# Last embedding step of the audio tower: PSUM bank assignment for the second half of layer 1, and the order of tensor-engine work in pipeline slot 3

A Trainium2 kernel in raw Bass, reviewed for correctness before it was run.

## The reference

~~~python
import numpy as np
import jax
import jax.numpy as jnp
def _softmax(x, axis=-1):
    return jax.nn.softmax(x, axis=axis)
def _gelu(x):
    return jax.nn.gelu(x, approximate=True)
def _silu(x):
    return jax.nn.silu(x)
def _sigmoid(x):
    return jax.nn.sigmoid(x)
def _layernorm(x, axis=-1, eps=1e-05):
    m = jnp.mean(x, axis=axis, keepdims=True)
    v = jnp.var(x, axis=axis, keepdims=True)
    return (x - m) / jnp.sqrt(v + eps)
def _scatter_add(tgt, idx, src, axis=0):
    return tgt.at[idx].add(src)
def _segment_sum(src, seg, n):
    return jax.ops.segment_sum(src, seg, n)
kernel_name = 'mk_audio_tower_d2_tok_audfeat1024_r4_10583d'
def setup_inputs(seed: int=0):
    np.random.seed(seed)
    _w = jnp.asarray
    def _rec_inputs():
        import jax
        import jax.numpy as jnp
        _rk = jax.random.key(seed)
        x = 7.22013e-05 + 1.00017 * jax.random.normal(jax.random.fold_in(_rk, 1), (64, 64, 256), jnp.float32)
        return x
    x = _rec_inputs()
    def _L0_tok_setup():
        import jax, jax.numpy as jnp
        import numpy as np
        PATCH_LEN = 16
        STRIDE = 8
        D_MODEL = 256
        def _patchify(x):
            B, V, T = x.shape
            pad = jnp.broadcast_to(x[:, :, -1:], (B, V, STRIDE))
            xp = jnp.concatenate([x, pad], axis=-1)
            L = (T + STRIDE - PATCH_LEN) // STRIDE + 1
            idx = jnp.arange(L)[:, None] * STRIDE + jnp.arange(PATCH_LEN)[None, :]
            patches = xp[:, :, idx]
            patches = jnp.transpose(patches, (0, 2, 1, 3))
            return patches.reshape(B, L, V * PATCH_LEN)
        key = jax.random.key(seed)
        k0, k1, k2, k3, k4 = jax.random.split(key, 5)
        B, V, T = (32, 64, 1024)
        c_in = V * PATCH_LEN
        x = jax.random.normal(k0, (B, V, T), dtype=jnp.float32)
        s1 = 1.0 / np.sqrt(c_in)
        s2 = 1.0 / np.sqrt(D_MODEL)
        W1 = jax.random.uniform(k1, (c_in, D_MODEL), jnp.float32, -s1, s1)
        b1 = jax.random.uniform(k2, (D_MODEL,), jnp.float32, -s1, s1)
        W2 = jax.random.uniform(k3, (D_MODEL, D_MODEL), jnp.float32, -s2, s2)
        b2 = jax.random.uniform(k4, (D_MODEL,), jnp.float32, -s2, s2)
        return {'x': x, 'W1': W1, 'b1': b1, 'W2': W2, 'b2': b2}
    _L0_tok_all = _L0_tok_setup()
    _L0_tok_in = {k: v for k, v in _L0_tok_all.items() if k in ('W1', 'b1', 'W2', 'b2')}
    del _L0_tok_all
    def _L0_attn_setup():
        import jax, jax.numpy as jnp
        import numpy as np
        B, S, H, NH = (2, 512, 256, 16)
        HD = H // NH
        SCALE = HD ** (-0.5)
        EPS = 1e-05
        def _weight_quant(w):
            scale = 1.0 / jnp.clip(jnp.mean(jnp.abs(w)), 1e-05)
            wq = jnp.clip(jnp.round(w * scale), -1.0, 1.0) / scale
            return w + jax.lax.stop_gradient(wq - w)
        def _act_quant(x):
            scale = 127.0 / jnp.clip(jnp.max(jnp.abs(x), axis=-1, keepdims=True), 1e-05)
            y = jnp.clip(jnp.round(x * scale), -128.0, 127.0) / scale
            return x + jax.lax.stop_gradient(y - x)
        def _bitlinear(x, w):
            mu = jnp.mean(x, axis=(1, 2), keepdims=True)
            var = jnp.var(x, axis=(1, 2), keepdims=True)
            x_norm = (x - mu) * jax.lax.rsqrt(var + EPS)
            return _act_quant(x_norm) @ _weight_quant(w).T
        key = jax.random.key(seed)
        kx, k1, k2, k3, k4 = jax.random.split(key, 5)
        x = jax.random.normal(kx, (B, S, H), dtype=jnp.float32)
        init = 0.02
        w_q = jax.random.normal(k1, (H, H), dtype=jnp.float32) * init
        w_k = jax.random.normal(k2, (H, H), dtype=jnp.float32) * init
        w_v = jax.random.normal(k3, (H, H), dtype=jnp.float32) * init
        w_o = jax.random.normal(k4, (H, H), dtype=jnp.float32) * init
        return {'x': x, 'w_q': w_q, 'w_k': w_k, 'w_v': w_v, 'w_o': w_o}
    _L0_attn_all = _L0_attn_setup()
    _L0_attn_in = {k: v for k, v in _L0_attn_all.items() if k in ('w_q', 'w_k', 'w_v', 'w_o')}
    del _L0_attn_all
    def _L0_ffn_setup():
        import jax, jax.numpy as jnp
        import numpy as np
        EXPERT_NUM = 8
        CAPACITY = 100
        key = jax.random.key(seed)
        k1, k2, k3 = jax.random.split(key, 3)
        B, S, H, E = (8, 512, 256, EXPERT_NUM)
        x = jax.random.normal(k1, (B, S, H), dtype=jnp.float32)
        w_gate = jax.random.normal(k2, (H, E), dtype=jnp.float32) * 0.02
        w_expert = jax.random.normal(k3, (H, H), dtype=jnp.float32) * 0.02
        b_expert = jnp.zeros((H,), dtype=jnp.float32)
        return {'x': x, 'w_gate': w_gate, 'w_expert': w_expert, 'b_expert': b_expert}
    _L0_ffn_all = _L0_ffn_setup()
    _L0_ffn_in = {k: v for k, v in _L0_ffn_all.items() if k in ('w_gate', 'w_expert', 'b_expert')}
    del _L0_ffn_all
    def _L1_attn_setup():
        import jax, jax.numpy as jnp
        import numpy as np
        B, L, D = (2, 2048, 256)
        key = jax.random.key(seed)
        ks = jax.random.split(key, 6)
        x = jax.random.normal(ks[0], (B, L, D), dtype=jnp.float32)
        mag = jnp.abs(jax.random.normal(ks[1], (D,), dtype=jnp.float32))
        ang = (2.0 * np.pi * jnp.arange(D) / D).astype(jnp.float32)
        phazor_real = mag * jnp.cos(ang)
        phazor_imag = mag * jnp.sin(ang)
        phazor_init_real = jax.random.normal(ks[2], (D,), dtype=jnp.float32)
        phazor_init_imag = jax.random.normal(ks[3], (D,), dtype=jnp.float32)
        last_conv_real = jax.random.normal(ks[4], (D,), dtype=jnp.float32)
        last_conv_imag = jax.random.normal(ks[5], (D,), dtype=jnp.float32)
        return {'x': x, 'phazor_real': phazor_real, 'phazor_imag': phazor_imag, 'phazor_init_real': phazor_init_real, 'phazor_init_imag': phazor_init_imag, 'last_conv_real': last_conv_real, 'last_conv_imag': last_conv_imag}
    _L1_attn_all = _L1_attn_setup()
    _L1_attn_in = {k: v for k, v in _L1_attn_all.items() if k in ('phazor_real', 'phazor_imag', 'phazor_init_real', 'phazor_init_imag', 'last_conv_real', 'last_conv_imag')}
    del _L1_attn_all
    def _L1_ffn_setup():
        import jax, jax.numpy as jnp
        import numpy as np
        E = 8
        TOP_K = 2
        DIM = 256
        HID = 512
        key = jax.random.key(seed)
        k1, k2, k3, k4, k5 = jax.random.split(key, 5)
        s = 0.02
        x = jax.random.normal(k1, (2, 512, DIM), dtype=jnp.float32)
        Wg = jax.random.normal(k2, (DIM, E), dtype=jnp.float32) * s
        W1 = jax.random.normal(k3, (E, DIM, HID), dtype=jnp.float32) * s
        W2 = jax.random.normal(k4, (E, DIM, HID), dtype=jnp.float32) * s
        W3 = jax.random.normal(k5, (E, HID, DIM), dtype=jnp.float32) * s
        return {'x': x, 'Wg': Wg, 'W1': W1, 'W2': W2, 'W3': W3}
    _L1_ffn_all = _L1_ffn_setup()
    _L1_ffn_in = {k: v for k, v in _L1_ffn_all.items() if k in ('Wg', 'W1', 'W2', 'W3')}
    del _L1_ffn_all
    return {'x': x, 'L0_tok_W1': _L0_tok_in['W1'], 'L0_tok_b1': _L0_tok_in['b1'], 'L0_tok_W2': _L0_tok_in['W2'], 'L0_tok_b2': _L0_tok_in['b2'], 'L0_attn_w_q': _L0_attn_in['w_q'], 'L0_attn_w_k': _L0_attn_in['w_k'], 'L0_attn_w_v': _L0_attn_in['w_v'], 'L0_attn_w_o': _L0_attn_in['w_o'], 'L0_ffn_w_gate': _L0_ffn_in['w_gate'], 'L0_ffn_w_expert': _L0_ffn_in['w_expert'], 'L0_ffn_b_expert': _L0_ffn_in['b_expert'], 'L1_attn_phazor_real': _L1_attn_in['phazor_real'], 'L1_attn_phazor_imag': _L1_attn_in['phazor_imag'], 'L1_attn_phazor_init_real': _L1_attn_in['phazor_init_real'], 'L1_attn_phazor_init_imag': _L1_attn_in['phazor_init_imag'], 'L1_attn_last_conv_real': _L1_attn_in['last_conv_real'], 'L1_attn_last_conv_imag': _L1_attn_in['last_conv_imag'], 'L1_ffn_Wg': _L1_ffn_in['Wg'], 'L1_ffn_W1': _L1_ffn_in['W1'], 'L1_ffn_W2': _L1_ffn_in['W2'], 'L1_ffn_W3': _L1_ffn_in['W3']}
def reference(x, L0_tok_W1, L0_tok_b1, L0_tok_W2, L0_tok_b2, L0_attn_w_q, L0_attn_w_k, L0_attn_w_v, L0_attn_w_o, L0_ffn_w_gate, L0_ffn_w_expert, L0_ffn_b_expert, L1_attn_phazor_real, L1_attn_phazor_imag, L1_attn_phazor_init_real, L1_attn_phazor_init_imag, L1_attn_last_conv_real, L1_attn_last_conv_imag, L1_ffn_Wg, L1_ffn_W1, L1_ffn_W2, L1_ffn_W3):
    import jax
    import jax.numpy as jnp
    def _L0_tok_ref(x, W1, b1, W2, b2):
        import jax, jax.numpy as jnp
        import numpy as np
        PATCH_LEN = 16
        STRIDE = 8
        D_MODEL = 256
        def _patchify(x):
            B, V, T = x.shape
            pad = jnp.broadcast_to(x[:, :, -1:], (B, V, STRIDE))
            xp = jnp.concatenate([x, pad], axis=-1)
            L = (T + STRIDE - PATCH_LEN) // STRIDE + 1
            idx = jnp.arange(L)[:, None] * STRIDE + jnp.arange(PATCH_LEN)[None, :]
            patches = xp[:, :, idx]
            patches = jnp.transpose(patches, (0, 2, 1, 3))
            return patches.reshape(B, L, V * PATCH_LEN)
        p = _patchify(x)
        h = jax.nn.relu(jnp.einsum('blc,cd->bld', p, W1) + b1)
        out = jnp.einsum('bld,de->ble', h, W2) + b2
        return out
    def _L0_attn_ref(x, w_q, w_k, w_v, w_o):
        import jax, jax.numpy as jnp
        import numpy as np
        B, S, H, NH = (2, 512, 256, 16)
        HD = H // NH
        SCALE = HD ** (-0.5)
        EPS = 1e-05
        def _weight_quant(w):
            scale = 1.0 / jnp.clip(jnp.mean(jnp.abs(w)), 1e-05)
            wq = jnp.clip(jnp.round(w * scale), -1.0, 1.0) / scale
            return w + jax.lax.stop_gradient(wq - w)
        def _act_quant(x):
            scale = 127.0 / jnp.clip(jnp.max(jnp.abs(x), axis=-1, keepdims=True), 1e-05)
            y = jnp.clip(jnp.round(x * scale), -128.0, 127.0) / scale
            return x + jax.lax.stop_gradient(y - x)
        def _bitlinear(x, w):
            mu = jnp.mean(x, axis=(1, 2), keepdims=True)
            var = jnp.var(x, axis=(1, 2), keepdims=True)
            x_norm = (x - mu) * jax.lax.rsqrt(var + EPS)
            return _act_quant(x_norm) @ _weight_quant(w).T
        bsz, seq_len, hidden = x.shape
        q = _bitlinear(x, w_q).reshape(bsz, seq_len, NH, HD).transpose(0, 2, 1, 3)
        k = _bitlinear(x, w_k).reshape(bsz, seq_len, NH, HD).transpose(0, 2, 1, 3)
        v = _bitlinear(x, w_v).reshape(bsz, seq_len, NH, HD).transpose(0, 2, 1, 3)
        scores = jnp.einsum('bhqd,bhkd->bhqk', q, k) * SCALE
        attn = jax.nn.softmax(scores, axis=-1)
        out = jnp.einsum('bhqk,bhkd->bhqd', attn, v)
        out = out.transpose(0, 2, 1, 3).reshape(bsz, seq_len, hidden)
        return _bitlinear(out, w_o)
    def _L0_ffn_ref(x, w_gate, w_expert, b_expert):
        import jax, jax.numpy as jnp
        import numpy as np
        EXPERT_NUM = 8
        CAPACITY = 100
        B, S, H = x.shape
        E, C = (EXPERT_NUM, CAPACITY)
        hs = x.reshape(-1, H)
        logits = hs @ w_gate
        probs = jax.nn.softmax(logits, axis=1)
        best = jnp.argmax(probs, axis=1)
        mask = jax.nn.one_hot(best, E, dtype=jnp.int32)
        gate = jnp.sum(probs * mask.astype(probs.dtype), axis=1)
        locations = jnp.cumsum(mask, axis=0) - 1
        mask = mask * (locations < C).astype(jnp.int32)
        loc_sum = jnp.sum(locations * mask, axis=1)
        new_gates = gate[:, None] * mask.astype(probs.dtype)
        loc_oh = jax.nn.one_hot(loc_sum, C, dtype=probs.dtype)
        combine = new_gates[:, :, None] * loc_oh[:, None, :]
        dispatch = (combine != 0).astype(hs.dtype)
        dispatched = jnp.einsum('tec,th->ech', dispatch, hs).reshape(E * C, H)
        expert_out = dispatched @ w_expert + b_expert
        combined = combine.reshape(-1, E * C) @ expert_out
        return combined.reshape(B, S, H)
    def _L1_attn_ref(x, phazor_real, phazor_imag, phazor_init_real, phazor_init_imag, last_conv_real, last_conv_imag):
        import jax, jax.numpy as jnp
        import numpy as np
        B, L, D = (2, 2048, 256)
        b, length, dim = x.shape
        dtype = x.dtype
        ph = jnp.exp(-(phazor_real * phazor_real + phazor_imag * phazor_imag)) * jnp.exp(1j * jnp.arctan2(phazor_imag, phazor_real))
        prog = jnp.power(ph[None, :], jnp.arange(length)[:, None])
        pinit = phazor_init_real + 1j * phazor_init_imag
        filt = prog * pinit[None, :]
        filt_fft = jnp.fft.fft(filt, n=2 * length, axis=0)
        x_fft = jnp.fft.fft(x.astype(jnp.complex64), n=2 * length, axis=1)
        conv = jnp.fft.ifft(filt_fft[None, :, :] * x_fft, axis=1)[:, :length, :]
        last = (last_conv_real + 1j * last_conv_imag)[None, None, :]
        conv_with_past = conv + last * prog[None, :, :] * ph[None, None, :]
        return conv_with_past.real.astype(dtype)
    def _L1_ffn_ref(x, Wg, W1, W2, W3):
        import jax, jax.numpy as jnp
        import numpy as np
        E = 8
        TOP_K = 2
        DIM = 256
        HID = 512
        B, T, C = x.shape
        xf = x.reshape(-1, C)
        logits = xf @ Wg
        top_w, top_i = jax.lax.top_k(logits, TOP_K)
        top_w = jax.nn.softmax(top_w, axis=-1)
        one_hot = jax.nn.one_hot(top_i, E, dtype=xf.dtype)
        combine = jnp.einsum('nk,nke->ne', top_w, one_hot)
        h = jnp.einsum('nc,ech->enh', xf, W1)
        g = jnp.einsum('nc,ech->enh', xf, W2)
        y = jnp.einsum('enh,ehc->enc', jax.nn.silu(h) * g, W3)
        out = jnp.einsum('enc,ne->nc', y, combine)
        return out.reshape(B, T, C)
    h = _L0_tok_ref(x, L0_tok_W1, L0_tok_b1, L0_tok_W2, L0_tok_b2)
    h = h + _L0_attn_ref(_layernorm(h, axis=-1), L0_attn_w_q, L0_attn_w_k, L0_attn_w_v, L0_attn_w_o)
    h = h + _L0_ffn_ref(_layernorm(h, axis=-1), L0_ffn_w_gate, L0_ffn_w_expert, L0_ffn_b_expert)
    h = h + _L1_attn_ref(_layernorm(h, axis=-1), L1_attn_phazor_real, L1_attn_phazor_imag, L1_attn_phazor_init_real, L1_attn_phazor_init_imag, L1_attn_last_conv_real, L1_attn_last_conv_imag)
    h = h + _L1_ffn_ref(_layernorm(h, axis=-1), L1_ffn_Wg, L1_ffn_W1, L1_ffn_W2, L1_ffn_W3)
    return h
_drawn_inputs = setup_inputs
def setup_inputs(seed=0):
    import zlib
    import numpy as np
    out = dict(_drawn_inputs(seed))
    spreads = {'L0_ffn_b_expert': (0.0, 0.411)}
    factors = {'L0_attn_w_q': 4.425,
     'L0_attn_w_k': 4.028,
     'L1_ffn_Wg': 7.398,
     'L1_ffn_W1': 6.893,
     'L1_ffn_W2': 6.738,
     'L1_ffn_W3': 6.773}
    for name, (base, spread) in spreads.items():
        noise = np.random.default_rng([zlib.crc32(name.encode()), seed]).standard_normal(out[name].shape)
        drawn = base * np.exp(spread * noise) if base else spread * noise
        out[name] = jnp.asarray(drawn.astype(out[name].dtype))
    for name, factor in factors.items():
        out[name] = (out[name] * factor).astype(out[name].dtype)
    return out
~~~

## The kernel before

This version passed the check below.

Parts that the change does not touch are left out, as marked.

~~~python
from contextlib import ExitStack
import concourse.bass as bass
from concourse import mybir
F32 = mybir.dt.float32
BF16 = mybir.dt.bfloat16
I32 = mybir.dt.int32
ALU = mybir.AluOpType
ACT = mybir.ActivationFunctionType
AX = mybir.AxisListType.X
def audio_tower_kernel(
    nc, x, W1, b1, W2, b2, w_q, w_k, w_v, w_o, w_gate, w_expert, b_expert,
    ph_re, ph_im, pi_re, pi_im, lc_re, lc_im, Wg, M1, M2, M3, out,
):
    P = 128
    B, V, T_IN = x.shape
    DM = W1.shape[1]
    CH = DM // P
    STRIDE = 8
    L = T_IN // STRIDE
    NTOK = B * L
    TILES = NTOK // P
    TS = 4
    STEPS = TILES // TS
    SB = B // STEPS
    SN = TS * P
    BT = P // L
    NH = 16
    HD = DM // NH
    DBLK = DM // 32
    VW = HD + 1
    E = w_gate.shape[1]
    DE = DM + E
    CAPACITY = 100
    HID = M1.shape[2]
    HC = HID // P
    EPS = 1e-5
    MAGIC = 12582912.0
    SLOTS = (2 * NTOK + E * (P - 1)) // P
    EARLY = 2 * TS
    FIRST = TILES - TS
    FULL_EARLY, FULL = ((2 * n * P - E * (P - 1) + P - 1) // P for n in (EARLY, FIRST))
    MORE = FULL - FULL_EARLY
    REST = SLOTS - FULL
    WHOLE = REST - E
    MIXED = FULL + E
    FAR = float(P * 1024)
    assert L == 32 and BT == TS and HD == 16 and STEPS == 4 and SLOTS % 2 == 1 and FULL % 2 == 1
    xs = nc.dram_tensor("mixture_rows_in", [NTOK, DM], F32, kind="Internal").ap()
    acc = nc.dram_tensor("mixture_rows_out", [NTOK + P, DM], F32, kind="Internal").ap()
# ... lines 50 to 52 left out
    with ExitStack() as ctx:
        def sb(name, shape, dt=F32):
            return ctx.enter_context(nc.sbuf_tensor(name, shape, dt))
        def sem(name):
            return ctx.enter_context(nc.semaphore(name))
# ... lines 58 to 80 left out
        WT = sb("WT", [P, CH, 4, DM], BF16)
        WE = sb("WE", [P, CH, DE])
# ... lines 83 to 90 left out
        H = sb("H", [P, TILES, DM])
        EO = sb("EO", [P, TS, DE])
# ... lines 93 to 102 left out
        QT = sb("QT", [P, TS, DBLK, 32])
        KT = sb("KT", [P, TS, DBLK, 64])
        Eb = sb("Eb", [P, 2, NH, 32])
        PT = sb("PT", [P, 2, NH, 32])
        O = [sb(f"O{u}", [P, TS, DM]) for u in range(2)]
        N3 = sb("N3", [P, TS, DM])
        xT3 = sb("xT3", [P, CH * SN])[:]
        RT = sb("RT", [P, CH * SN])[:]
        X4 = [part(m, 0, TS * DM).rearrange("p (t d) -> p t d", t=TS) for m in (Eb, PT, x1, vtok)]
        VX_W = BT * TS * NH * VW
# ... lines 113 to 117 left out
        RH = 3
# ... lines 119 to 160 left out
        SR = SB1
# ... lines 162 to 166 left out
        CT = sb("CT", [P, CH, L + 1])
        ST = sb("ST", [P, CH, L + 1])
# ... lines 169 to 190 left out
        psum = ctx.enter_context(nc.psum_tensor("psum", [P, 8, 512], F32))
# ... lines 192 to 231 left out
        a_norm3, a_norm4, a_ternaryT, a_pad, a_hidden, a_xqT = (
            sem(n) for n in "a_norm3 a_norm4 a_ternaryT a_pad a_hidden a_xqT".split())
        a_qkv, a_exp, a_oqT, a_norm2T, a_norm3T, a_norm4T = (
            sem(n) for n in "a_qkv a_exp a_oqT a_norm2T a_norm3T a_norm4T".split())
# ... lines 236 to 250 left out
        def step_of(slot, lag):
            i = slot - lag
            return i if 0 <= i < STEPS else None
        LAGS = range(6)
        A_LAG, B_LAG, C_LAG, D_LAG, N_LAG, S_LAG = LAGS
        SLOTS_OF_STEPS = STEPS + C_LAG
        @block.sync
        def _(sp):
# ... lines 259 to 266 left out
            for s in range(2):
                sp.dma_start(W1s[64 * s:64 * s + 64], w1_v[s]).then_inc(d_w1, 16)
            for n, w in enumerate((w_q, w_k, w_v, w_o)):
                sp.dma_start(wraw[:, n, :].rearrange("p (c i) -> p c i", c=CH),
# ... lines 271 to 313 left out
        def _(pool):
# ... lines 315 to 317 left out
            for t, v in ((ident_b, 0.0), (ident, 0.0), (tri_b, 1.0), (batch_mean, 1.0 / L), (ones_e, 1.0),
                         (ones, 1.0), (ones_b, 1.0), (mhalf, -0.5), (mask2, 0.0), (zeros, 0.0)):
                gp.memset(t if t is zeros else t[:], v).then_inc(g_const, 1)
            gp.iota(rank_w[:], pattern=[[-1, E]], base=E, channel_multiplier=0,
                    allow_small_or_imprecise_dtypes=True).then_inc(g_const, 1)
# ... lines 323 to 367 left out
            for slot in range(SLOTS_OF_STEPS):
                iA, iB, iC, iD, iN, iS = (step_of(slot, lag) for lag in LAGS)
                if iA == 0:
                    pool.wait_ge(a_decay, 1)
                    gp.memset(RT, 0.0).then_inc(g_decay, 1)
# ... lines 373 to 410 left out
            def fetch(j):
# ... lines 412 to 421 left out
                wait(pool, p_slotT, j - 1)
                rows = xs[0:(EARLY if j < FULL_EARLY else FIRST) * P, :] if j < FULL else xs
                gp.indirect_dma_start(xrow[:, j % 2, :], None, rows,
                                      bass.IndirectOffsetOnAxis(ap=src_i[:, j:j + 1], axis=0)
                                      ).then_inc((d_fetch0, d_fetch1)[j % 2], 16)
            def deliver(j):
# ... lines 428 to 436 left out
                elif j < MIXED:
                    to = acc
                else:
                    to = out_rows
                if j == FULL:
# ... lines 442 to 447 left out
                wait(pool, d_deliver, 16 * j)
                gp.indirect_dma_start(to, bass.IndirectOffsetOnAxis(ap=(src_i if j < FULL else dst_i)[:, j:j + 1], axis=0),
                                      yrow[:, j % 4, :], None, compute_op=ALU.add).then_inc(d_deliver, 16)
            fetch(0)
# ... lines 452 to 466 left out
        def _(act):
# ... lines 468 to 481 left out
            for n, v in enumerate((ph_re, ph_im, pi_re, pi_im, lc_re, lc_im)):
                act.dma_start(vec[:, n, :], v.rearrange("(c p) -> p c", p=P),
                              allow_slow_non_contiguous=True).then_inc(d_vec, 16)
            act.dma_start(b1c[:], b1.rearrange("(c p) -> p c", p=P), allow_slow_non_contiguous=True).then_inc(d_b, 16)
            act.dma_start(biases[:, 0, :], b2.partition_broadcast(P)).then_inc(d_b, 16)
            act.dma_start(biases[:, 1, :], b_expert.partition_broadcast(P)).then_inc(d_b, 16)
# ... lines 488 to 497 left out
                act.wait_ge(v_gate_in, i + 1)
                a.activation(r0[:, 3], r0[:, 2], ACT.Exp).then_inc(a_gate, 1)
            def norm(S, i, rows, ready, signal):
                act.wait_ge(ready, i + 1)
                for t in range(TS):
                    a.activation(rows[:, t, :], H[:, TS * i + t, :], ACT.Identity, bias=S["am"][:, t:t + 1],
                                 scale=S["rstd"][:, t:t + 1]).then_inc(signal, 1)
            def att_columns(i):
                act.wait_ge(p_oqT, i + 1)
                wait(act, p_proj, TS * i)
                a.activation(oqT[:].rearrange("p c n -> p (c n)"), bank[3].bitcast(BF16), ACT.Copy).then_inc(a_oqT, 1)
            def att_quant(i):
                act.wait_ge(v_att_scale, i + 1)
                for t in range(TS):
                    r = a.activation(O[i % 2][:, t, :], O[i % 2][:, t, :], ACT.Copy, bias=MAGIC,
                                     scale=SD["s"][:, t:t + 1])
                r.then_inc(a_att_quant, 1)
            def norm2_rows(i):
                act.wait_ge(v_norm2, i + 1)
                for t in range(TS):
                    a.activation(O[i % 2][:, t, :], H[:, TS * i + t, :], ACT.Identity, bias=SD["am"][:, t:t + 1],
                                 scale=SD["rstd"][:, t:t + 1]).then_inc(a_norm2, 1)
            def norm2_columns(i):
                act.wait_ge(p_norm2T, i + 1)
                a.activation(xT.rearrange("p c n -> p (c n)"), banks(0), ACT.Copy).then_inc(a_norm2T, 1)
            def expert_rows(i, tiles=range(TS)):
                wait(act, v_ffn_added, i)
                for t in tiles:
                    act.wait_ge(p_expert, TS * i + t + 1)
                    a.activation(EO[:, t, :], bank[6 + t % 2][:, 0:DE], ACT.Copy).then_inc(a_expert, 1)
            def keys_masked(i):
                act.wait_ge(v_qk, i + 1)
                kT = ktok[:, 1, :].rearrange("p (t n k) -> p t n k", t=TS, n=DBLK)
                for h in range(2):
                    r = a.activation(KT[:, :, :, 32 * h:32 * (h + 1)], kT, ACT.Copy, scale=head_mask[:, h:h + 1])
                r.then_inc(a_k_masked, 1)
            for slot in range(SLOTS_OF_STEPS):
                iA, iB, iC, iD, iN, iS = (step_of(slot, lag) for lag in LAGS)
                together = iB is not None and iD is not None
                def hidden(c):
                    act.wait_ge(p_layer1, CH * iA + c + 1)
                    wait(act, p_layer2, TS * iA)
                    a.activation(h1T[:, c, :], bank[6 + c], ACT.Relu, bias=b1c[:, c:c + 1]).then_inc(a_hidden, 1)
                if iA is not None:
                    if iA + 1 < STEPS:
                        pad(iA + 1)
                    if iC is not None and not together:
                        exps(iC, range(0, 2))
                    hidden(0)
                    if iA == 0:
                        hidden(1)
                    if iA + 1 < STEPS:
                        sort_x(iA + 1)
                if iN is not None and not (iN <= 1):
                    gate_exp(iN)
                if together:
                    act.wait_ge(v_norm1_in, together_of(iB))
                    wait(act, p_expert, TS * done(slot - 1, D_LAG))
                    wait(act, v_xq_rows, iB)
                    for t in range(TS):
                        r = a.activation(x1[:, t, :], H[:, TS * iB + t, :], ACT.Identity, bias=nm1[:, t:t + 1],
                                         scale=SB1["rstd"][:, t:t + 1])
                    r.then_inc(a_norm1, 1)
                    att_quant(iD)
                elif iD is not None:
                    att_quant(iD)
                if iN is not None and (iN <= 1):
                    gate_exp(iN)
                if iC is not None and (together or iA is None):
                    exps(iC, range(0, 2))
                if together:
                    act.wait_ge(v_scales, iB + 1)
                    for t in range(TS):
                        r = a.activation(x1[:, t, :], x1[:, t, :], ACT.Copy, bias=MAGIC, scale=SB1["s"][:, t:t + 1])
                    r.then_inc(a_in_quant, 1)
                def embed(i):
                    for k in range(2):
                        act.wait_ge(p_layer2, TS * i + 2 * (k + 1))
                        r = a.activation(H[:, TS * i + 2 * k:TS * i + 2 * k + 2, :].rearrange("p t d -> p (t d)"),
                                         bank[6 + k], ACT.Copy)
                    r.then_inc(a_embed, 1)
                if iA == 0:
                    embed(0)
                    for c in range(CH):
                        act.wait_ge(p_ternaryT, c + 1)
                        a.activation(WT[:, c].rearrange("p w d -> p (w d)"), bank[4 + c].bitcast(BF16), ACT.Copy
                                     ).then_inc(a_ternaryT, 1)
                if iD is not None:
                    att_columns(iD)
                if iB is not None:
                    act.wait_ge(p_xqT, iB + 1)
                    wait(act, p_qkv, TS * iB)
                    a.activation(xqT[:].rearrange("p c n -> p (c n)"), bank[4].bitcast(BF16), ACT.Copy).then_inc(a_xqT, 1)
                if iA is not None and iA > 0:
                    hidden(1)
                if iC is not None and iN is None:
                    exps(iC, range(2, BT))
                if iA is not None and iC is not None:
                    embed(iA)
                if iB is not None:
                    act.wait_ge(v_scales, iB + 1)
# ... lines 599 to 602 left out
                    for t in range(TS):
# ... lines 604 to 608 left out
                        a.activation(vtok[:, t, :, 0:HD],
                                     bank[(2, 4)[t % 2]][:, 0:DM].rearrange("p (h d) -> p h d", d=HD),
                                     ACT.Copy, scale=SB1["sw"][:, 2, t:t + 1]).then_inc(a_qkv, 1)
                if iA is not None and iA > 0 and iC is None:
                    embed(iA)
                if iC is not None and iN is not None:
                    exps(iC, range(2, BT))
# ... lines 616 to 652 left out
            norm(SR, 1, X4[1], v_norm4_in, a_norm4)
            att_columns(STEPS - 1)
            norm4_columns(1)
            act.wait_ge(p_scores, BT * STEPS)
# ... lines 657 to 738 left out
        def _(dve):
# ... lines 740 to 745 left out
            def own(n=None):
                dve.wait_ge(v_chain, chain[0] if n is None else n)
            asked = [0]
            def ask(ins):
# ... lines 750 to 946 left out
            def expert_gate(i, z):
# ... lines 948 to 959 left out
                own()
            def expert_part(i, tiles):
                return [ln(v.scalar_tensor_tensor(H[:, TS * i + t_, :], EO[:, t_, 0:DM], rg[:, 5, t_:t_ + 1],
                                                  H[:, TS * i + t_, :], ALU.mult, ALU.add)) for t_ in tiles]
# ... lines 964 to 1093 left out
            def att_rows(i):
                dve.wait_ge(p_values, BT * (i + 1))
                wait(dve, p_norm2T, i - 1)
                HB = NH // 4
# ... lines 1098 to 1353 left out
            def wrap_slots():
# ... lines 1355 to 1357 left out
                own()
            def slots_hot(which, tiles, n, s):
                v.tensor_tensor(in_slot[which], kt(s[:, :, 0:tiles], n),
                                slot_no[:, 0:n].rearrange("p (k t s) -> p k t s", k=1, t=1).to_broadcast([P, 2, tiles, n]),
                                ALU.is_equal).then_inc(v_hot, 1)
            def table_tiles(which, tiles, n):
                dve.wait_ge(v_hot, which + 1)
                v.tensor_tensor(tables[which][:, :, :, 0, :], in_slot[which], kt(tile_no[:, :, 0:tiles], n), ALU.mult
                                ).then_inc(v_tile, 1)
            def row_in_slot(lo, n):
# ... lines 1368 to 1418 left out
            def gates_of(n, ts):
# ... lines 1420 to 1426 left out
                own(gate_low(ts))
            def gate_tables(which, tiles, n):
                if which > 0:
                    dve.wait_ge(d_xs[(1, STEPS - 1)[which - 1]], 16)
                for m in range(3):
                    r = v.tensor_tensor(gate_table[which][:, :, :, m, :], in_slot[which],
                                        kt(gate_part[:, m, :, 0:tiles], n), ALU.mult)
                r.then_inc(v_gate_table, 1)
            def slot_gates(which, lo, n, z):
# ... lines 1436 to 1519 left out
                    slot_gates(1, FULL_EARLY, MORE, bank[4])
                    ssm_added(3, SR, [bank[1], bank[7]])
                if j == 10:
                    answered()
                    minus_mean(SR, v_norm4_in)
                if j == 11:
                    dve.wait_ge(p_logits, STEPS)
                    top_two(FIRST, TS, bank[7])
                if j == 12:
                    dve.wait_ge(p_places2, 3)
                    own(ranks(FIRST, TS, bank[1]))
                    rest_blocks(bank[1][:, TS * E:(TS + 1) * E])
                    positions(TILES, ALU.is_le, R_lim, R_at)
                if j == 13:
                    move_last(TILES)
                    pair_slots(TILES)
                    wrap_slots()
                    slots_hot(2, TILES, REST, far_slot)
                    table_tiles(2, TILES, REST)
                if j == 14:
                    rows_of(FIRST, TS)
                    rows_hot(3)
                    rest_experts()
                    dve.wait_ge(p_table, 3)
                    token_of(bank[1], FULL, REST)
                    rest_targets(bank[1], FULL, REST)
                if j == 15:
                    gates_of(3, slice(FIRST, TILES))
                    gate_tables(2, TILES, REST)
                if j == 16:
                    slot_gates(2, FULL, REST, bank[7])
            with dve.Fori(0, REST // 2) as t_:
                slot_gate(2 * t_ + FULL, 1)
                slot_gate(2 * t_ + FULL + 1, 0)
        @block.tensor
        def _(pe):
            mm = nc.tensor.matmul
            tr = nc.tensor.transpose
            def keep_busy(n, z):
                for _ in range(n):
                    mm(z, ident_b[:], bias3[:].rearrange("p a d -> p (a d)"), start=True, stop=True)
            def layer1(i, c, lo=0, hi=STRIDE):
                if c == 0 and lo == 0:
                    if i == 0:
                        pe.wait_ge(d_w1, 32)
                    wait(pe, v_sorted, i)
                    wait(pe, a_embed, i)
                order = list(range(RH, STRIDE)) + list(range(RH))
                for n, r in list(enumerate(order))[lo:hi]:
                    if i == 0 and c == 0:
                        if r < RH:
                            pe.wait_ge(a_plane, r + 1)
                        else:
                            pe.wait_ge(v_plane, r - RH + 1)
                    elif r == 0 and c == 0:
                        pe.wait_ge(a_sorted, i)
                    last = mm(bank[6 + c], W1s[:, r, P * c:P * (c + 1)],
                              xr[:, i % 2, r].rearrange("p b l -> p (b l)"),
                              start=(n == 0), stop=(n == STRIDE - 1))
                if hi == STRIDE:
                    last.then_inc(p_layer1, 1)
            def layer2(i):
                pe.wait_ge(a_hidden, CH * (i + 1))
                if i == 0:
                    pe.wait_ge(d_w2, 16)
                    pe.wait_ge(v_biases, 1)
                for t in range(TS):
                    z = bank[6 + t // 2][:, DM * (t % 2):DM * (t % 2 + 1)]
                    for c in range(CH):
                        mm(z, h1T[:, c, P * t:P * (t + 1)], W2s[:, c, :], start=(c == 0), stop=False)
                    mm(z, ones_b[:], bias3[:, 0, :], start=False, stop=True).then_inc(p_layer2, 1)
            def scores(i, slot, batches):
                pe.wait_ge(a_k_masked, i + 1)
                wait(pe, a_norm2T, done(slot - 1, D_LAG))
                wait(pe, a_norm3T, done(slot - 1, N_LAG))
                for b in batches:
                    wait(pe, v_less_max, BT * i + b - 1)
                    for n in range(DBLK):
                        for t in range(TS):
                            last = mm(bank[b % 2][32 * t:32 * t + 32, 64 * n:64 * n + 64],
                                      QT[32 * b:32 * b + 32, t, n, :], KT[32 * b:32 * b + 32, t, n, :],
                                      start=True, stop=True)
                    last.then_inc(p_scores, 1)
            def values(i, slot, batches):
                pe.wait_ge(d_vp, 16 * BT * TS * (i + 1))
                if slot < STEPS:
                    pe.wait_ge(a_xqT, slot)
                    pe.wait_ge(v_xq_rows, slot)
                    wait(pe, a_oqT, done(slot, D_LAG))
                else:
                    wait(pe, a_qkv, TS * done(slot, B_LAG))
                pe.wait_ge(v_probsT, BT * i + batches[-1] + 1)
                for h in range(NH):
                    w = TS * VW
                    for b in batches:
                        last = mm(bank[2 + h // 4][32 * b:32 * b + 32, w * (h % 4):w * (h % 4 + 1)],
                                  PT[:, b % 2, h, :], Vx[:, b, :, h, :], start=True, stop=True)
                last.then_inc(p_values, len(batches))
            def state_rows(i, z):
                pe.wait_ge(v_ssm_out, i + 1)
                for t in range(TS):
                    for c in range(CH):
                        last = tr(z[t // 2][:, DM * (t % 2) + P * c:DM * (t % 2) + P * (c + 1)],
                                  uR[i % 2][:, SN * c + P * t:SN * c + P * (t + 1)], ident[:])
                last.then_inc(p_ssm_rows, 1)
            def norm3_columns(i, z):
                for t in range(TS):
                    pe.wait_ge(a_norm3, TS * i + t + 1)
                    for c in range(CH):
# ... lines 1629 to 1636 left out
            def logits(i, z):
                pe.wait_ge(a_norm4T, i + 1)
                for t in range(TS):
                    for c in range(CH):
                        last = mm(z[:, E * t:E * (t + 1)], x4T[i][:, c, P * t:P * (t + 1)],
                                  Wgs[:, c, :], start=(c == 0), stop=(c == CH - 1))
                last.then_inc(p_logits, 1)
            def places0(i, to):
# ... lines 1645 to 1647 left out
                here = TS * i
                mm(z, tri_b[:], mk[:, here:here + TS, :], start=True, stop=False)
                for n in range(here):
                    mm(z, ones_b[:], mk[:, n:n + 1, :].to_broadcast([P, TS, E]), start=False, stop=False)
                for t in range(TS - 1):
                    last = mm(z[:, t + 1:TS, :], ones_b[:], mk[:, here + t:here + t + 1, :].to_broadcast([P, TS - 1 - t, E]),
                              start=False, stop=(t == TS - 2))
                last.then_inc(p_places, 1)
            def att_mean(i):
                pe.wait_ge(v_batch_att, i + 1)
                mm(bank[3][:, 0:2 * TS], batch_mean[:], SD["bs"][:].rearrange("p a t -> p (a t)"),
                   start=True, stop=True).then_inc(p_batch_att, 1)
            def att_columns(i):
                pe.wait_ge(v_oq_rows, i + 1)
                for c in range(CH):
# ... lines 1663 to 1665 left out
                last.then_inc(p_oqT, 1)
            def att_proj(i):
                pe.wait_ge(a_oqT, i + 1)
                for t in range(TS):
                    for c in range(CH):
                        last = mm(bank[6 + t // 2][:, DM * (t % 2):DM * (t % 2 + 1)], oqT[:, c, P * t:P * (t + 1)],
                                  WT[:, c, 3, :], start=(c == 0), stop=(c == CH - 1))
                    last.then_inc(p_proj, 1)
            def norm2_columns(i):
# ... lines 1675 to 1680 left out
                last.then_inc(p_norm2T, 1)
            def expert_rows(i, tiles=range(TS)):
                pe.wait_ge(a_norm2T, i + 1)
                pe.wait_ge(v_att_added, i + 1)
                for t in tiles:
                    wait(pe, a_expert, TS * i + t - 1)
                    z = bank[6 + t % 2]
                    mm(z[:, 0:DE], xT[:, 0, P * t:P * (t + 1)], WE[:, 0, :], start=True, stop=False)
                    mm(z[:, 0:DM], ones_b[:], bias3[:, 1, :], start=False, stop=False)
                    mm(z[:, 0:DE], xT[:, 1, P * t:P * (t + 1)], WE[:, 1, :], start=False, stop=True
                       ).then_inc(p_expert, 1)
            def batch_mean_in(i, slot):
                pe.wait_ge(v_batch_in, i + 1)
                wait(pe, v_att_rows, done(slot - 1, C_LAG))
                mm(bank[2][:, 0:TS], batch_mean[:], SB1["bs"][:, 0, :], start=True, stop=True).then_inc(p_batch_in, 1)
            def in_columns(i):
                if i == 0:
# ... lines 1698 to 1704 left out
            def qkv(i, slot):
                pe.wait_ge(a_xqT, i + 1)
                if slot < STEPS:
                    wait(pe, v_att_rows, done(slot, C_LAG))
                else:
                    wait(pe, a_oqT, done(slot, D_LAG))
                pe.wait_ge(v_xq_rows, i + 1)
                for t in range(TS):
                    wait(pe, a_qkv, TS * i + t - 1)
                    for c in range(CH):
                        mm(bank[(3, 5)[t % 2]], xqT[:, c, P * t:P * (t + 1)],
                           WT[:, c, 0:2, :].rearrange("p w d -> p (w d)"), start=(c == 0), stop=(c == CH - 1))
                    for c in range(CH):
                        last = mm(bank[(2, 4)[t % 2]][:, 0:DM], xqT[:, c, P * t:P * (t + 1)],
                                  WT[:, c, 2, :], start=(c == 0), stop=(c == CH - 1))
                    last.then_inc(p_qkv, 1)
            layer1(0, 0)
            pe.wait_ge(g_const, 19)
            pe.wait_ge(v_abs_sum, 1)
            mm(bank[2][:, 0:4], ones[:], wsum[:], start=True, stop=True).then_inc(p_abs_sum, 1)
            layer1(0, 1)
            layer2(0)
            pe.wait_ge(v_ternary, 1)
            for c in range(CH):
                for w in range(4):
                    for o in range(CH):
                        last = tr(bank[4 + c].bitcast(BF16)[:, DM * w + P * o:DM * w + P * (o + 1)],
                                  wter[:, w, o, P * c:P * (c + 1)], ident_b[:])
                last.then_inc(p_ternaryT, 1)
            layer1(1, 0, 0, 4)
            batch_mean_in(0, 1)
            layer1(1, 0, 4)
            layer1(1, 1, 0, 3)
            in_columns(0)
            layer1(1, 1, 3)
            qkv(0, 1)
            layer2(1)
            layer1(2, 0, 0, 3)
            scores(0, 2, range(0, 2))
            layer1(2, 0, 3, 6)
            batch_mean_in(1, 2)
            layer1(2, 0, 6)
            scores(0, 2, range(2, BT))
            layer1(2, 1, 0, 2)
            in_columns(1)
            layer1(2, 1, 2)
            values(0, 2, range(0, 2))
            layer2(2)
            values(0, 2, range(2, BT))
            qkv(1, 2)
            layer1(3, 0, 0, 5)
            pe.wait_ge(v_att_rows, 1)
            pe.wait_ge(a_qkv, TS * 2)
            att_mean(0)
            layer1(3, 0, 5)
            scores(1, 3, range(0, 2))
            layer1(3, 1, 0, 2)
            batch_mean_in(2, 3)
            layer1(3, 1, 2, 5)
            scores(1, 3, range(2, BT))
            layer1(3, 1, 5, 7)
            att_columns(0)
            layer1(3, 1, 7)
            in_columns(2)
            pe.wait_ge(a_hidden, CH * STEPS)
            att_proj(0)
            values(1, 3, range(0, 2))
            pe.wait_ge(v_att_added, 1)
            layer2(3)
            values(1, 3, range(2, BT))
            keep_busy(5, bank[0])
            qkv(2, 3)
            wait(pe, v_less_max, BT * done(3, C_LAG))
            norm2_columns(0)
            pe.wait_ge(a_qkv, TS * 3)
            att_mean(1)
            pe.wait_ge(d_we, 48)
            pe.wait_ge(a_embed, STEPS)
            expert_rows(0)
            for slot in range(STEPS, SLOTS_OF_STEPS):
                iA, iB, iC, iD, iN, iS = (step_of(slot, lag) for lag in LAGS)
                if iN is not None and not (iN <= 1):
                    places0(iN, bank[6])
                if iB is not None:
                    batch_mean_in(iB, slot)
                    keep_busy(6, bank[0])
                if iC is not None:
                    scores(iC, slot, range(0, 2))
                if iN is not None and (iN <= 1):
                    places0(iN, bank[6])
                if iC is not None:
                    scores(iC, slot, range(2, BT))
                if iD is not None:
                    att_columns(iD)
                if iB is not None:
                    in_columns(iB)
                if iD is not None:
                    wait(pe, a_expert, TS * done(slot - 1, D_LAG))
                    wait(pe, v_kept, done(slot, N_LAG))
                    att_proj(iD)
                if iB is not None:
                    qkv(iB, slot)
                if iC is not None:
                    values(iC, slot, range(0, 2))
                if iN is not None:
                    wait(pe, v_less_max, BT * done(slot, C_LAG))
                    wait(pe, a_norm2T, done(slot - 1, D_LAG))
                    norm3_columns(iN, bank[0:2])
                if iC is not None:
                    values(iC, slot, range(2, BT))
                if iD is not None:
                    wait(pe, v_less_max, BT * done(slot, C_LAG))
                    wait(pe, a_norm3T, done(slot, N_LAG))
                    norm2_columns(iD)
                    expert_rows(iD, range(0, 1))
                    if iC == 2:
                        pe.wait_ge(a_expert, TS * iD)
                        keep_busy(6, bank[7])
                        pe.wait_ge(v_att_rows, 3)
                        att_mean(2)
                    expert_rows(iD, range(1, TS))
            def places2(n, lo, hi, counted, z):
                pe.wait_ge(v_mask2, n + 1)
                w = hi - lo + counted
                zt = z[:, 0:w * E].rearrange("p (t e) -> p t e", e=E)
                mm(zt, tri_b[:], mask2[:, lo:lo + w, :], start=True, stop=False)
                for t in range(lo + w - 1):
                    here = max(t + 1, lo)
                    last = mm(zt[:, here - lo:w, :], ones_b[:], mask2[:, t:t + 1, :].to_broadcast([P, lo + w - here, E]),
                              start=False, stop=(t == lo + w - 2))
                last.then_inc(p_places2, 1)
            def slot_tables(n, tiles, width, z):
                pe.wait_ge(a_part, n + 1)
                pe.wait_ge(v_tile, n + 1)
                for t in range(tiles):
                    pe.wait_ge(v_row, t // TS + 1)
                    for k in range(2):
                        last = mm(z[:, 0:2 * width], in_row[t // TS][:, k, t % TS, :],
                                  tables[n][:, k, t].rearrange("p w a -> p (w a)"),
                                  start=(t == 0 and k == 0), stop=(t == tiles - 1 and k == 1))
                last.then_inc(p_table, 1)
            def gate_columns(n, tiles, width, z):
                pe.wait_ge(v_gate_table, n + 1)
                for t in range(tiles):
                    for k in range(2):
                        last = mm(z[:, 0:3 * width], in_row[t // TS][:, k, t % TS, :],
                                  gate_table[n][:, k, t].rearrange("p w a -> p (w a)"),
                                  start=(t == 0 and k == 0), stop=(t == tiles - 1 and k == 1))
                last.then_inc(p_gate_table, 1)
            last = STEPS - 1
# ... lines 1855 to 1857 left out
            pe.wait_ge(a_expert, TS * last)
            keep_busy(10, bank[2])
            pe.wait_ge(v_ssm_added, 1)
            keep_busy(10, bank[2])
            places0(2, bank[6])
            pe.wait_ge(v_ssm_added, 1)
# ... lines 1864 to 1866 left out
            norm4_columns(0, bank[0:2])
            keep_busy(4, bank[2])
            logits(0, bank[2])
            keep_busy(12, bank[7])
            att_columns(last)
            norm4_columns(1, bank[0:2])
            pe.wait_ge(v_kept, 3)
            att_proj(last)
            logits(1, bank[2][:, E * TS:])
            pe.wait_ge(v_ssm_added, 2)
            keep_busy(8, bank[4])
            norm3_columns(2, bank[4:6])
            places2(0, 0, EARLY, 1, bank[2])
            norm2_columns(last)
            pe.wait_ge(v_att_added, STEPS)
            keep_busy(4, bank[6])
            expert_rows(last, range(0, 1))
            keep_busy(4, bank[7])
            slot_tables(0, EARLY, FULL_EARLY, bank[3])
            expert_rows(last, range(1, TS))
# ... lines 1887 to 1892 left out
            def slot_rows(j, u, loads):
                pe.wait_ge(slot_in[u], loads)
                if isinstance(j, int) and j == 0:
                    pe.wait_ge(a_norm4T, 2)
                else:
                    pe.wait_ge(a_slotT, j)
                for c in range(CH):
                    last = tr(bank[0][:, P * c:P * (c + 1)], xrow[:, u, P * c:P * (c + 1)], ident[:])
                last.then_inc(p_slotT, 1)
            def slot_up(j, u):
                e = pe.value_load(exi[0:1, bass.ds(j, 1)], min_val=0, max_val=E - 1)
                pe.wait_ge(a_slotT, j + 1)
                for w, z, signal in ((M1s, bank[2], p_up_h), (M2s, bank[3], p_up_g)):
                    for c in range(CH):
                        last = mm(z, xrT[:, u, c, :], w[:, bass.ds(e, 1), c, :].rearrange("p a h -> p (a h)"),
                                  start=(c == 0), stop=(c == CH - 1))
                    last.then_inc(signal, 1)
# ... lines 1910 to 1916 left out
            def slot_down(j, u):
# ... lines 1918 to 1921 left out
                for c in range(HC):
                    last = mm(bank[6][:, 0:DM], actT[:, u, c, :],
                              M3s[:, bass.ds(e, 1), c, :].rearrange("p a d -> p (a d)"),
                              start=(c == 0), stop=(c == HC - 1))
# ... lines 1926 to 1963 left out
            def slot_step(j, u, loads):
# ... lines 1965 to 1979 left out
                slot_down(j, u)
            keep_busy(6, bank[2])
            slot_rows(0, 0, 16)
            gate_columns(0, EARLY, FULL_EARLY, bank[1])
# ... lines 1984 to 1992 left out
_INS = ['x', 'L0_tok_W1', 'L0_tok_b1', 'L0_tok_W2', 'L0_tok_b2', 'L0_attn_w_q', 'L0_attn_w_k', 'L0_attn_w_v',
# ... lines 1994 to 1996 left out
_OUTS = [((64, 32, 256), 'float32')]
def kernel(**inputs):
# ... lines 1999 to 2004 left out
    for name in _INS:
        a = _np.ascontiguousarray(inputs[name])
        arrays[f"in_{name}_dram"] = a
        args.append(nc.dram_tensor(f"in_{name}_dram", a.shape, _mybir.dt.from_np(a.dtype), kind="ExternalInput").ap())
    for i, (shape, dtype) in enumerate(_OUTS):
        dt = _mybir.dt.from_np(_np.dtype(dtype))
        args.append(nc.dram_tensor(f"out_{i}_dram", shape, dt, kind="ExternalOutput").ap())
# ... lines 2012 to 2016 left out
~~~

## The change

In slot 3 the tensor engine finishes the last patch-embedding step while it also runs the attention projection of step 0. The change accumulates the second half of layer 1 of that step in bank 5, so that bank 7 is free earlier and `att_proj(0)` can run before layer 1 ends, waiting only for the first half's ReLU. Layer 2 of the last step is split around the second group of `values`, where it takes the place of the five filler matmuls, so the tensor engine has real work while the probabilities are prepared.

~~~diff
--- before.py
+++ after.py
@@ -536,9 +536,10 @@
                 together = iB is not None and iD is not None
                 def hidden(c):
                     act.wait_ge(p_layer1, CH * iA + c + 1)
                     wait(act, p_layer2, TS * iA)
-                    a.activation(h1T[:, c, :], bank[6 + c], ACT.Relu, bias=b1c[:, c:c + 1]).then_inc(a_hidden, 1)
+                    z = bank[5] if iA == STEPS - 1 and c == 1 else bank[6 + c]
+                    a.activation(h1T[:, c, :], z, ACT.Relu, bias=b1c[:, c:c + 1]).then_inc(a_hidden, 1)
                 if iA is not None:
                     if iA + 1 < STEPS:
                         pad(iA + 1)
                     if iC is not None and not together:
@@ -1558,8 +1559,9 @@
             def keep_busy(n, z):
                 for _ in range(n):
                     mm(z, ident_b[:], bias3[:].rearrange("p a d -> p (a d)"), start=True, stop=True)
             def layer1(i, c, lo=0, hi=STRIDE):
+                z = bank[5] if i == STEPS - 1 and c == 1 else bank[6 + c]
                 if c == 0 and lo == 0:
                     if i == 0:
                         pe.wait_ge(d_w1, 32)
                     wait(pe, v_sorted, i)
@@ -1572,19 +1574,19 @@
                         else:
                             pe.wait_ge(v_plane, r - RH + 1)
                     elif r == 0 and c == 0:
                         pe.wait_ge(a_sorted, i)
-                    last = mm(bank[6 + c], W1s[:, r, P * c:P * (c + 1)],
+                    last = mm(z, W1s[:, r, P * c:P * (c + 1)],
                               xr[:, i % 2, r].rearrange("p b l -> p (b l)"),
                               start=(n == 0), stop=(n == STRIDE - 1))
                 if hi == STRIDE:
                     last.then_inc(p_layer1, 1)
-            def layer2(i):
+            def layer2(i, tiles=range(TS)):
                 pe.wait_ge(a_hidden, CH * (i + 1))
                 if i == 0:
                     pe.wait_ge(d_w2, 16)
                     pe.wait_ge(v_biases, 1)
-                for t in range(TS):
+                for t in tiles:
                     z = bank[6 + t // 2][:, DM * (t % 2):DM * (t % 2 + 1)]
                     for c in range(CH):
                         mm(z, h1T[:, c, P * t:P * (t + 1)], W2s[:, c, :], start=(c == 0), stop=False)
                     mm(z, ones_b[:], bias3[:, 0, :], start=False, stop=True).then_inc(p_layer2, 1)
@@ -1761,19 +1763,19 @@
             layer1(3, 1, 0, 2)
             batch_mean_in(2, 3)
             layer1(3, 1, 2, 5)
             scores(1, 3, range(2, BT))
+            att_columns(0)
             layer1(3, 1, 5, 7)
-            att_columns(0)
+            pe.wait_ge(a_hidden, CH * STEPS - 1)
+            att_proj(0)
             layer1(3, 1, 7)
             in_columns(2)
-            pe.wait_ge(a_hidden, CH * STEPS)
-            att_proj(0)
             values(1, 3, range(0, 2))
             pe.wait_ge(v_att_added, 1)
-            layer2(3)
+            layer2(3, range(0, 1))
             values(1, 3, range(2, BT))
-            keep_busy(5, bank[0])
+            layer2(3, range(1, TS))
             qkv(2, 3)
             wait(pe, v_less_max, BT * done(3, C_LAG))
             norm2_columns(0)
             pe.wait_ge(a_qkv, TS * 3)
~~~

## The check

The check is the build for the chip, then a run in the instruction-level simulator with its race detector on. The run must end, and the outputs must be finite and agree with the reference within bounds. The ways it can end:

A. it passes
B. a data race: two accesses to the same memory (SBUF, PSUM or DRAM) that nothing orders, a PSUM bank conflict among them
C. a semaphore race: a wait that different increments can meet, or an increment or clear that is not ordered with a wait and can change what the wait sees
D. deadlock or hang: instructions wait on each other for ever, whether the build finds the cycle, the simulator stops, or the run times out
E. NaN or inf turns up in an output or on the way
F. wrong values: finite, but they differ from the reference by more than the check allows
G. a read of memory that was never written or still holds another tile's data, or an access out of bounds
H. the build refuses the kernel: no space, an operand or instruction that the hardware rules do not allow, or a check of the builder such as low-precision accumulation
I. the chip stops the program with an error

## The review, before the run

The riskiest item is bank 5, which gains a new tenant in slot 3. The steps there are iA=3, iB=2, iC=1, iD=0.

**Bank 5 before the new use.** Its last writers before that are `values(0, 2, ...)` and the odd tiles of `qkv(1, 2)`. The tensor engine has passed `pe.wait_ge(v_att_rows, 1)` and `pe.wait_ge(a_qkv, TS * 2)` before `layer1(3, 1, 0, 2)`. These are the semaphores that `qkv` itself uses to recycle banks 3 and 5, so the start looks safe.

**Bank 5 during accumulation.** The work interleaved with the group goes elsewhere:
- `batch_mean_in` writes bank 2.
- `scores` writes banks 0 and 1.
- `att_columns` is read from bank 3.
- `att_proj` writes banks 6 and 7.

No other `start=True` falls in bank 5 while the group is open.

**Bank 5 after accumulation.** The reader is ScalarE's `hidden(1)`, now with `z = bank[5]`. The next writer is `values(1, 3, range(0, 2))`, through `bank[2 + h // 4]`. Heads 12 to 15 land in bank 5, partitions 0 to 63, columns 0 to 271. `hidden(1)` reads all 128 partitions and 512 columns, so the two overlap.

The waits between them are as follows:
- `pe.wait_ge(a_xqT, slot)` asks for 3. In slot 3 ScalarE runs `att_columns(0)`, then the `xqT` copy that raises `a_xqT` to 3, and only then `hidden(1)`. The wait can be met before `hidden(1)` starts.
- `v_xq_rows` ≥ 3 concerns the quantised input rows, which follow `a_in_quant`. That is earlier in ScalarE's order.
- `a_oqT` ≥ 1 is raised before `a_xqT`.
- `v_probsT` ≥ 6 needs the exponentials of batches 0 and 1, which ScalarE issues before `hidden(1)`.
- `d_vp` ≥ 512 concerns value tokens from `qkv` of steps 0 and 1.

The old `pe.wait_ge(a_hidden, CH * STEPS)` stood before both `att_proj(0)` and `values`. It is now `CH * STEPS - 1` = 7, which covers only `hidden(0)`. The wait for 8 next appears inside `layer2(3, range(0, 1))`, after the first `values` call. Nothing visible orders the ScalarE read before the tensor-engine write.

In time, 24 matmuls into banks 2 to 4 come first. The read may therefore finish in practice and the numbers may come out right, but that is not an ordering. The Trainium skill's PSUM page says two engines on one bank and quadrant need a semaphore, and that the hardware does not arbitrate. This is the place that deserves the least trust.

**Banks 6 and 7.** `att_proj(0)` overwrites bank 6 after `a_hidden` ≥ 7, so `hidden(0)` of step 3 is done. Bank 7 last held layer 2 of step 2. `layer1(3, 0)` waits for `a_embed` ≥ 3, which covers that read. `layer2(3)` still follows `v_att_added` ≥ 1. Safe.

**Counts.** `p_layer1` reaches 8, `a_hidden` 8 and `p_layer2` 16, as before. The split of `layer2` repeats an already satisfied wait and still emits four increments. `embed(3)` waits for 14 and 16.

**Deadlock.** `att_proj(0)` needs `a_oqT`. ScalarE reaches that without the final layer 1 part or `in_columns(2)`, so the earlier position is reachable. `values(1, 3, range(2, BT))` now precedes three tiles of layer 2. ScalarE issues the exponentials for those batches before `embed(3)`, so it does not block. VectorE would block only if it waited on step 3's embedding before preparing those probabilities. That code is not shown, and such an order is unlikely.

**Values, shapes, build.** Bank 5 is a full [128, 512] fp32 bank, like bank 7. ScalarE and the tensor engine select `z` by the same condition. The removed `keep_busy` had no consumer. Tile 1 of layer 2 clears bits in bank 6 only after tile 0's group has closed. `h1T` keeps its `p_layer2` ≥ 12 guard.

Chances: A 9%, B 83%, C 1%, D 4%, E 0.5%, F 1.5%, G 0.5%, H 0.3%, I 0.2%.

Forecast: B

## The result

The version failed with a data race.

~~~text
PsumBankConflict: PSUM bank conflict (core 0): PE WRITE(psum) and the earlier Activation READ(psum) both use PSUM bank 5, partitions 0-31, and nothing orders them: the earlier instruction is Activation instruction #86 and engine PE is only synchronized with Activation instructions through #85. Two engines may not access one 2048-byte PSUM bank within the same 32-partition quadrant at the same time, reads included and whether or not their bytes overlap (here partitions 0-127 on Activation and 0-31 on PE): the bank is one single-ported RAM per partition and the hardware does not arbitrate. On trn2 the NEFF runs to completion and NRT reports TRAINIUM_NC_ERROR_TYPE_PSUM_COLLISION (NRT_EXEC_COMPLETED_WITH_ERR, code 1004), a colliding read can return corrupted data and a colliding Activation or DVE write is mostly dropped; measured for every pairing of a PE write, an Activation read or write and a DVE read or write in one block, clean across quadrants and across banks. Order the two with a semaphore wait, or put them on different banks. (neuron-cc's scheduler fences such pairs, in a pass concourse does not run; Tile serializes the accesses to each PSUM bank.)
Prior Instruction I-798 : ACT Activation wait:S[p_layer2]>=12 out=[dt.float32@M1s_set+6912:[[8192, 128], [1, 512]]] in=[dt.float32@psum_set+2560:[[4096, 128], [1, 512]], dt.float32@b1c_set+1:[[2, 128], [1, 1]], 1, 0] func=ActivationFunctionType.Relu  update:S[a_hidden]++1
Current Instruction I-3551 :  PE Matmult out=[dt.float32@psum_set+2560:[[4096, 32], [1, 68]]] in=[dt.float32@M1s_set+204:[[8192, 128], [272, 4], [1, 17]], dt.float32@PT_set+384:[[1024, 128], [1, 32]]] start_tensor_calc=True stop_tensor_calc=True tile_size=(128, 32) tile_position=(0, 0) 
~~~

## The repair

A later version passed the same check. Against the failing version:

~~~diff
--- before.py
+++ after.py
@@ -1764,18 +1764,19 @@
             batch_mean_in(2, 3)
             layer1(3, 1, 2, 5)
             scores(1, 3, range(2, BT))
             att_columns(0)
             layer1(3, 1, 5, 7)
             pe.wait_ge(a_hidden, CH * STEPS - 1)
             att_proj(0)
             layer1(3, 1, 7)
             in_columns(2)
+            pe.wait_ge(a_hidden, CH * STEPS)
             values(1, 3, range(0, 2))
             pe.wait_ge(v_att_added, 1)
             layer2(3, range(0, 1))
             values(1, 3, range(2, BT))
             layer2(3, range(1, TS))
             qkv(2, 3)
             wait(pe, v_less_max, BT * done(3, C_LAG))
             norm2_columns(0)
             pe.wait_ge(a_qkv, TS * 3)
~~~

## Why

**The two instructions.** The tool message names both sides of the race.
- The earlier one is ScalarE's ReLU. Its input is `psum_set+2560`, and 2560 = 5 × 512, so it reads bank 5 over 128 partitions and 512 columns.
- Its bias `b1c_set+1` gives c = 1. Its wait `p_layer2>=12` equals `TS * iA`, so iA = 3. It is `hidden(1)` of step 3, now with `z = bank[5]`.
- The later one is a matmul into bank 5, 32 partitions by 68 columns, and 68 = `TS * VW`. In `PT`, offset 384 = 12 × 32. In `Vx`, offset 204 = 12 × 17. It is head 12 of batch 0, because `bank[2 + h // 4]` with h = 12 is bank 5.
- In the new order this fits `values(1, 3, range(0, 2))`. Twenty-four matmuls (12 heads, 2 batches) go to banks 2 to 4 before it.

**Why nothing orders them.** In slot 3 `values` waits on five semaphores, and its only waits that name ScalarE directly are `a_xqT` and `a_oqT`. For slot 3 the wait `pe.wait_ge(a_xqT, slot)` asks for 3. ScalarE gives that third increment with the `xqT` copy of slot 3, and the next work in its code is `hidden(1)`. The message agrees: the reader is Activation #86, and PE is synchronized only through #85. The message does not name #85, but the copy is the natural candidate.

The semaphore that covers the read is `a_hidden`. With CH = 2 it rises twice per step. `hidden(0)` of step 3 makes it 7 and `hidden(1)` makes it 8. The failing version waits for `CH * STEPS - 1` = 7 before `att_proj(0)`. The wait for 8 comes next inside `layer2(3, range(0, 1))`, one call too late for the first `values`.

**Why the older version was safe.** There `hidden(1)` read bank 7, which `values` never writes, and the wait for `CH * STEPS` also stood before `values`. The change moved the read into a bank that `values` uses and, in the same edit, lowered that wait to 7. Together these two edits made the race. With a wait for 8 in front of `values`, the use of bank 5 passes the check, as the repair shows.

**The repair.** Its one line, `pe.wait_ge(a_hidden, CH * STEPS)`, stands after `in_columns(2)` and before `values(1, 3, range(0, 2))`. The eighth increment is attached to the ReLU itself, so the wait holds the tensor engine until the read of bank 5 is complete. This is a cure and not a way of quieting the checker.

The wait cannot block on later tensor-engine work along the lines shown. `hidden(1)` needs `p_layer1` ≥ 8, which `layer1(3, 1, 7)` raises earlier. The `xqT` copy in front of it needs `p_xqT` ≥ 3, and `in_columns(2)`, whose body is left out, also stands earlier. The repaired version ran to its end.

The second `values` group and `qkv(2, 3)` also write bank 5. They follow `layer2(3, range(0, 1))` and were already ordered by its own wait for 8.

**What has no part in it.** The split of `layer2`, the dropped `keep_busy(5, bank[0])`, the move of `att_columns(0)` and the earlier `att_proj(0)` behind the wait for 7 all stay in the repaired version, which passes.

**Not settled.** The message reports missing order. It does not show that the read and write overlap in time, nor whether any value came out wrong.

## On a chip

It can do harm on a chip: the PSUM page of the Trainium skill says a TensorE write and a ScalarE read on one bank and quadrant at the same time are not arbitrated, that the run ends with status 1004, and that the colliding read mostly returns wrong data, which here would enter `h1T` and the last embedding step. The harm needs the write to start before the read has ended (a write wholly before the read would also replace the layer 1 sums that the ReLU takes); 24 small matmuls stand ahead of the write, and no chip run is shown.

## The review in hindsight

The review was right, on the letter and on the place. The deciding step was to list the waits in front of `values(1, 3, range(0, 2))` and place each in ScalarE's code order: "The wait can be met before `hidden(1)` starts." The tool's "only synchronized with Activation instructions through #85", with the reader at #86, says the same.

The second step was the count. The moved wait had become 7, "which covers only `hidden(0)`", and the wait for 8 next appears in `layer2`, after the first `values` call.

It also mapped heads 12 to 15 to bank 5, partitions 0 to 63, and counted 24 matmuls before them. The conflict in the message is head 12 of batch 0. It did not let the likely timing stand in for an order: "The read may therefore finish in practice and the numbers may come out right, but that is not an ordering."

Its other closures, on banks 6 and 7, the counts and deadlock, fit the repaired version, which keeps those parts of the change and passes.

## What to carry to other kernels

When a change moves an accumulation to another PSUM bank, list every later writer of the new bank, including those that reach it through an index such as `bank[2 + h // 4]`, and find the wait that covers the last read there. When a wait is lowered or moved, check each piece of work that now runs ahead of the old count, not only the one the move was meant to help. A semaphore raised by the reader's engine just before the read does not cover the read: attach the increment to the reading instruction itself, to a later compute instruction of that engine or to a drain after the read, since a later sequencer-only instruction such as a nop can raise it before the read has ended.
